# A change to a kernel

A Trainium2 kernel in raw Bass. Each change is traced through the code before it is run; then its result is given, and at the end why.

## The kernel

This version passes the check below. Parts that the changes do not touch are left out, as marked.

~~~python
from contextlib import ExitStack
import concourse.bass as bass
from concourse import mybir
F32 = mybir.dt.float32
F32R = mybir.dt.float32r
I32 = mybir.dt.int32
U32 = mybir.dt.uint32
BF16 = mybir.dt.bfloat16
ALU = mybir.AluOpType
ACT = mybir.ActivationFunctionType
AX = mybir.AxisListType
P = 128
B, T, C = 4, 512, 128
NT = T // P
TT = B * NT
H0, BD, HS = 16, 16, 8
WIN = 64
G = 2
HG = H0 // G
PAD = WIN - 1
TP = PAD + T + 1
JQ = WIN // 4
NG = 8
ORDER = (1, 0, 2, 3)
E0, K0, I0 = 16, 4, 128
LIMIT, ALPHA = 7.0, 1.702
H1, HD = 16, 8
HQ = 4
# ... lines 29 to 33 left out
ROWS = 4 * GROUPS * P
# ... lines 35 to 38 left out
RING = 4
WIDE = 3
BLK = 32
SPAN = BLK + WIN - 1
# ... lines 43 to 55 stand in the diff
SCALE1 = float(C) ** -0.5
# ... lines 57 to 59 left out
    def inc(self, instruction, by=1):
# ... lines 61 to 63 left out
def chain_of(engine, count):
    def link(instruction):
        engine.wait_ge(count.sem, count.inc(instruction))
# ... lines 67 to 81 stand in the diff
    ctx = ExitStack()
    with ctx:
        def sb(name, shape, dt=F32, where=ctx):
            return where.enter_context(nc.sbuf_tensor(name, shape, dt))
# ... lines 86 to 89 left out
        ident = sb("ident", [P, P])
# ... lines 91 to 101 left out
        with ExitStack() as l0:
            first_layer(nc, t_in, l0, sb, psum, sem, ident, ACC, nhalf, stats, mv, rstd, carried)
# ... lines 104 to 136 left out
def first_layer(nc, t_in, l0, sb, psum, sem, ident, ACC, nhalf, stats, mv, rstd, carried):
    x = t_in["L0_attn_x"].rearrange("b t c -> (b t) c").rearrange("(n p) c -> p n c", p=P)
    attT, wcp, route, b2r, d_zero, _ = carried
    xnT = sb("xnT", [P, B, TP], F32, l0)
    rows = sb("rows", [P, TT, XROW], F32, l0)
# ... lines 142 to 151 left out
    goali = sb("goali", [P, NTILE0], U32, l0)
# ... lines 153 to 158 left out
    index = sb("index", [E0, 32], F32, l0)
# ... lines 160 to 162 left out
    wad = sb("wad", [P, G, 2, P], F32, l0)
    PT = sb("PT", [P, WIN], F32, l0)
    lred = sb("lred", [P, 2, 4, 32], F32, l0)
    mz = sb("mz", [P, JQ, WIN], F32, l0)
    bdmg = sb("bdmg", [P, 1], F32, l0)
    bdo = sb("bdo", [P, 1], F32, l0)
    wval = sb("wval", [P, C], F32, l0)
    lones = sb("lones", [P, 4, 32], F32, l0)
# ... lines 171 to 176 stand in the diff
    d_attn_w, d_gate_w, d_mlp_w = sem("d_attn_w"), sem("d_gate_w"), sem("d_mlp_w")
    xs = nc.dram_tensor("xs", [ROWS, C], F32, kind="Internal").ap()
    carried[-1].append(xs)
    band = nc.dram_tensor("band", [NT, P, 32 * P], F32, kind="Internal").ap()
    xs0 = nc.dram_tensor("xs0", [ROWS0, XROW], F32, kind="Internal").ap()
# ... lines 182 to 198 stand in the diff
        wcol = sb("wcol", [P, 2], F32, su)
        wblk = sb("wblk", [P, 2, HG, BD], F32, su)
        rel = sb("rel", [WIN, BD], F32, su)
        relT = sb("relT", [BD, WIN], F32, su)
# ... lines 203 to 209 left out
        bpart = sb("bpart", [P, 4, P], BF16, su)
# ... lines 211 to 217 stand in the diff
        eq = sb("eq", [P, TT, E0], F32, su)
# ... lines 219 to 224 stand in the diff
        xn_ready, tf_ready = sem("xn_ready"), sem("tf_ready")
# ... lines 226 to 229 left out
        def _(sp):
            for b in range(B):
                sp.dma_start(X[:, NT * b:NT * b + NT, :], x[:, NT * b:NT * b + NT, :]).then_inc(d_x[b], 16)
            with nc.allow_non_contiguous_dma(reason="small weights"):
                sp.dma_start(w1r[:], dram_rows(t_in["L0_ffn_mlp1_w"], 0, [[2 * C, I0], [2 * I0 * C, E0], [1, C]])).then_inc(d_mlp_w, 16)
                sp.dma_start(w2r[:], t_in["L0_ffn_mlp2_w"].rearrange("e h i -> h e i")).then_inc(d_mlp_w, 16)
                sp.dma_start(wval[:], t_in["L0_attn_W_val"]).then_inc(d_small, 16)
                for half in range(2):
                    sp.dma_start(wcp[64 * half:64 * half + 64, :, :],
                                 t_in["L0_attn_W_cproj"].rearrange("(g r) n -> r g n", g=G)).then_inc(d_small, 16)
                sp.dma_start(b2r[:], t_in["L0_ffn_mlp2_b"]).then_inc(d_small, 16)
            sp.wait_ge(small_pool, 3)
            zeros = Z[:, ZQ:JQ, :].rearrange("p q t -> p (q t)")
            flat = xs0.rearrange("(p n) c -> p (n c)", p=P)
# ... lines 244 to 249 stand in the diff
            sp.wait_ge(mlp_sb, 8)
            sp.dma_start(w2d.rearrange("e p c -> p e c"), w2T[:]).then_inc(d_small, 16)
        @block.gpsimd
        def _(pool):
            link = chain_of(pool, s_pool)
            link(pool.memset(ident[:], 0.0))
            pool.affine_select(out=ident[:], in_=ident[:], compare_op=ALU.not_equal, fill=1.0, base=0,
                               pattern=[[-1, P]], channel_multiplier=1).then_inc(small_pool, 1)
            link(pool.memset(nhalf[:], -0.5))
            link(pool.memset(ones8[:], 1.0))
            link(pool.affine_select(out=mask8[:], in_=ones8[:], compare_op=ALU.is_ge, fill=0.0, base=0,
# ... lines 261 to 266 stand in the diff
                                    base=-PAD, pattern=[[1, WIN]], channel_multiplier=1))
# ... lines 268 to 280 left out
            pool.tensor_copy(mt2[:], mt[:].rearrange("t (q j) -> t q j", j=4).unsqueeze(2).to_broadcast([WIN, JQ, 32, 4])
                             ).then_inc(small_pool, 1)
# ... lines 283 to 422 left out
        def _(pe):
            def rows(b):
# ... lines 425 to 487 left out
            pe.wait_ge(small_pool, 4)
# ... lines 489 to 496 left out
    items_reduced, banks_free = sem("items_reduced"), sem("banks_free")
    strain_ready, gelu_done, th_ready = sem("strain_ready"), sem("gelu_done"), sem("th_ready")
    tok_turned, tok_moved, h_ready, xg_ready, sig_ready, s_ready, y_ready, y_used = (
        sem(n) for n in ("moe_turned", "moe_moved", "h_ready", "xg_ready", "sig_ready", "s_ready", "y_ready", "y_used"))
    d_scatter, d_w2, goals_ready = sem("d_scatter0"), sem("d_w2_"), sem("goals_ready")
    d_xl, d_ys, d_w1 = ([sem(f"{what}_{n}_") for n in range(2)] for what in ("d_xl", "d_ys", "d_w1"))
    d_yg = (d_parts, d_w2)
# ... lines 504 to 507 left out
    d_in = [[sem(f"d_band_in{k}_{half}") for half in range(2)] for k in range(NT)]
    band_pe, band_act, band_dve, vw_pe, vw_sb, nd_pe, rc_ready, att_ready = (
        sem(n) for n in ("band_pe", "band_act", "band_dve", "vw_pe", "vw_sb", "nd_pe", "rc_ready", "att_ready"))
    wide_zero, side_pe, side_sb = sem("wide_zero"), sem("side_pe"), sem("side_sb")
# ... lines 512 to 518 stand in the diff
            a = ACC[:, t, :]
            ins = v.scalar_tensor_tensor(out=a, in0=yg[k % 2][:, t, :], scalar=gates0[:, k, t:t + 1], in1=a, op0=ALU.mult, op1=ALU.add)
        ins.then_inc(added, 1)
    def gate_values(pool):
        link = chain_of(pool, s_pool)
        for k in range(K0):
            link(pool.tensor_tensor(gt, key, top[:, :, k:k + 1].to_broadcast([P, TT, E0]), ALU.subtract))
            link(pool.tensor_scalar(gt, gt, 0.0, 1.0, ALU.is_equal, ALU.mult))
            link(pool.tensor_tensor(gt, gt, route[:], ALU.mult))
            for w in (8, 4, 2):
                link(pool.tensor_tensor(gt[:, :, 0:w], gt[:, :, 0:w], gt[:, :, w:2 * w], ALU.add))
# ... lines 530 to 543 stand in the diff
                since = attT[0:E0, 0, 1, 2 * I0:2 * I0 + 2 * NTILE0].rearrange("p (n t) -> p n t", n=2)
                own = attT[0:E0, 0, 1, 2 * I0 + 2 * NTILE0:2 * I0 + 3 * NTILE0]
            rest = ring[:, RING - 1, 0]
            halves = ring[:, RING - 1, 1].bitcast(BF16)
            third = rest.rearrange("p b t -> p (b t)").bitcast(BF16)[:, 0:B * T].rearrange("p (b t) -> p b t", b=B)
            parts = (halves[:, :, 0:T], halves[:, :, T:2 * T], third)
            LG = psum(f"LG{g}", [P, 2, 2, T], lp)
            SD = psum(f"SD{g}", [P, 2, T], lp)
            PH = psum(f"PH{g}", [P, T], lp)
            PY = psum(f"PY{g}", [P, 4, C], lp)
            block = lp.enter_context(nc.Block())
# ... lines 555 to 561 stand in the diff
                    if n >= 2:
                        sp.wait_ge(tok_turned, n - 1)
                        sp.wait_ge(goals_ready, n - 1)
                    sp.dma_start(xl[:, n % 2], xs0[4 * P * n:4 * P * n + 4 * P, :].rearrange("(n p) c -> p n c", p=P)).then_inc(d_xl[n % 2], 16)
                def weights1(n):
                    if n >= 2:
                        sp.wait_ge(h_ready, n - 1)
                    for a in range(4):
                        e = sp.value_load(owneri[0:1, 4 * n + a:4 * n + a + 1], min_val=0, max_val=E0 - 1)
                        sp.dma_start(w1s[:, n % 2, a, :], w1d[bass.ds(e, 1), :, :].rearrange("o p i -> p (o i)")).then_inc(d_w1[n % 2], 16)
                def weights2(n):
                    if n:
                        sp.wait_ge(y_ready, n)
# ... lines 575 to 586 stand in the diff
                                     zeros.rearrange("p q t -> p (q t)").rearrange("p (g r) -> p g r", g=NG)).then_inc(d_zero, 16)
                    flat = xs.rearrange("(p n) c -> p (n c)", p=P)
                    span = GROUPS * 4 * C // 4
                    for i in range(4):
# ... lines 591 to 619 stand in the diff
                def goals(n):
                    pool.wait_ge(d_xl[n % 2], 16 * (n // 2 + 1))
                    slots, pairs = xl[:, n % 2, :, C:C + K0], xl[:, n % 2, :, C + K0:XROW]
# ... lines 623 to 625 left out
                    link(pool.tensor_tensor(match[:, :, 0:2], match[:, :, 0:2], match[:, :, 2:4], ALU.add))
# ... lines 627 to 649 stand in the diff
                                                    bounds_check=ROWS0 - 1, oob_is_err=True).then_inc(d_scatter, 16)
                goals(groups[0])
                for n in groups:
# ... lines 653 to 668 stand in the diff
                    if it > 7:
                        return
# ... lines 671 to 677 stand in the diff
                    v.wait_ge(th_ready, Q0 + q + 1)
                    t0 = first_step(4 * q)
                    zq = Z[:, q, t0:T]
# ... lines 681 to 723 left out
                def move_out(n):
                    if n is not None:
                        v.wait_ge(y_ready, n + 1)
                        if n >= 2:
                            v.wait_ge(d_ys[n % 2], 64 * (n // 2))
# ... lines 729 to 735 stand in the diff
                    item(5, it)
                    move_out(before)
# ... lines 738 to 747 left out
                    move_out(A)
# ... lines 749 to 770 stand in the diff
                glu_out(moe_groups(g, 7)[1])
                move_out(moe_groups(g, 7)[1])
                logits(1, 15)
            @block.scalar
            def _(act):
                def gelu(n, it):
# ... lines 777 to 779 left out
                        return
# ... lines 781 to 787 stand in the diff
                    f = 2 * pe_item(g, it, n)
                    tiles = ring[:, slot, 0, :, t0:T]
                    act.wait_ge(sd_ready, f + 1)
                    act.activation(ring[:, slot, 1, 0:2, t0:T], SD[:, :, t0:T], ACT.Gelu).then_inc(sd_taken, 1)
                    act.activation(tiles, tiles, ACT.Gelu)
                    act.wait_ge(sd_ready, f + 2)
                    act.activation(ring[:, slot, 1, 2:4, t0:T], SD[:, :, t0:T], ACT.Gelu).then_inc(gelu_done, 1)
# ... lines 795 to 801 stand in the diff
                                   bias=bdo[:, 0:1], scale=0.5).then_inc(th_ready, 1)
                def sig(n):
                    if n is not None:
                        act.wait_ge(xg_ready, n + 1)
                        act.activation(t2[:], xg[:], ACT.Tanh, scale=ALPHA / 2).then_inc(sig_ready, 1)
                def body(it):
# ... lines 808 to 816 left out
                    gelu(8, it)
# ... lines 818 to 826 stand in the diff
                    body(it)
            @block.tensor
            def _(pe):
                def reduce(n, it):
# ... lines 831 to 835 left out
                    slot, par, t0 = n % RING, q % 2, first_step(j)
                    if n % 4 == 0:
                        pe.wait_ge(banks_free, Q0 + q + 1)
                    pe.wait_ge(gelu_done, N0 + j + 1)
                    for s in range(2):
                        for b in range(B):
                            mm = pe.matmul(LG[32 * b:32 * b + 32, par, s, t0:T], lred[:, s, n % 4, :], ring[:, slot, s, b, t0:T],
                                           start=(n % 4 == 0), stop=(n % 4 == 3))
                    mm.then_inc(items_reduced, 1)
# ... lines 845 to 863 stand in the diff
                                      start=True, stop=False)
                    for i in range(2):
                        for q in range(4):
                            mm = pe.matmul(SD[32 * q:32 * q + 32, i, t0:T], eyes[0:96, 4, :], DS[0:96, q, 2 * half + i, PAD + t0:PAD + T],
                                           start=False, stop=True)
                    mm.then_inc(sd_ready, 1)
                def count():
# ... lines 871 to 884 left out
                def tables():
                    pe.wait_ge(small_dve, 7)
                    pe.matmul(PYf[:, 2 * P:2 * P + NTILE0], b1r[:, 0:2 * I0:2], own[:], start=True, stop=True)
                    pe.matmul(PYf[0:32, 3 * P:3 * P + NTILE0], index[:], own[:], start=True, stop=True).then_inc(small_pe, 1)
# ... lines 889 to 902 left out
                def expert_out(n):
                    if n is not None:
                        pe.wait_ge(s_ready, n + 1)
                        pe.wait_ge(d_w2, 64 * (n + 1))
                        pe.wait_ge(y_used, n)
                        for a in range(4):
                            mm = pe.matmul(PY[:, a, :], xg[:, P * a:P * a + P], w2s[:, a, :], start=True, stop=True)
                        mm.then_inc(y_ready, 1)
                def body(it):
                    A, B_ = moe_groups(g, it)
# ... lines 913 to 919 stand in the diff
                    strain(5, it, 0)
                    turn(B_)
                    strain(5, it, 1)
# ... lines 923 to 934 left out
                    strain(10, it, 0)
                    strain(10, it, 1)
                if g == 0:
# ... lines 938 to 953 stand in the diff
            rc = Z[:, 0, 0:2 * P].rearrange("p (a t) -> p a t", a=2)
            ZT = psum(f"ZT{g}", [P, JQ, P], sm)
            WB = psum(f"WB{g}", [P, 4, 4, P], sm)
            block = sm.enter_context(nc.Block())
            M0 = NT * g
# ... lines 959 to 962 left out
            def parts_of(k):
                return ((0, HALF), (HALF, NG)) if k == 0 else ((0, NG),)
            def scored(k):
# ... lines 966 to 971 stand in the diff
                if k == 0 and part == 0 or 0 < k < NT - 1:
                    return d_out[k], 16 * (g + 1)
                return d_out[NT - 1], 32 * g + (32 if k else 16)
# ... lines 975 to 979 left out
            def read(engine, k, half, only=None):
                engine.wait_ge(wide_zero, (WIDE + 1) * g + min(k, WIDE - 1) + 1)
                if k >= WIDE:
                    engine.wait_ge(band_pe, 8 * (M0 + k - WIDE + 1))
                for part, (f, l) in enumerate(parts_of(k)):
                    if only not in (None, part):
                        continue
                    engine.wait_ge(*written(k, part))
# ... lines 988 to 1003 stand in the diff
                def write(k):
                    for part, (f, l) in enumerate(parts_of(k)):
# ... lines 1006 to 1011 stand in the diff
# ... lines 1012 to 1015 left out
                if g == G - 1:
                    for k in range(2):
# ... lines 1018 to 1023 stand in the diff
                v.tensor_tensor(zh, zh, mz[:], ALU.add).then_inc(zm_ready, 1)
                def weigh(k):
                    m, par = M0 + k, k % 2
# ... lines 1027 to 1030 left out
                    for f, l in parts_of(k):
                        v.tensor_reduce(mx[:, par, 4 * f:4 * l], zt[:, 4 * f:4 * l], AX.XY, ALU.max).then_inc(mx_ready, 1)
                        v.wait_ge(mx_ready, 5 * g + (k + 1 if k else f // HALF) + 1)
                        v.tensor_tensor(diffs[par][:, 4 * f:4 * l], zt[:, 4 * f:4 * l],
                                        mx[:, par, 4 * f:4 * l].unsqueeze(2).unsqueeze(3).to_broadcast([P, 4 * (l - f), JQ, 4]),
                                        ALU.subtract).then_inc(zs_ready, 1)
                def turn(k):
                    if k == 0:
                        v.wait_ge(ex_ready, 5 * g + 5)
                    for i in range(1, 8, 2):
                        v.wait_ge(band_pe, 8 * (M0 + k) + i + 1)
                        v.tensor_copy(wtT[:, 4 * i:4 * i + 4, :], turned(i)).then_inc(band_dve, 1)
# ... lines 1043 to 1048 left out
                def bias(i):
                    v.wait_ge(side_pe, 2 * i + 2)
                    a = ACC[:, NT * i:NT * i + NT, :]
                    v.tensor_tensor(a, a, WB[:, 2], ALU.add).then_inc(side_sb, 1)
                for k in range(NT):
                    weigh(k)
                if g == G - 1:
                    for k in range(2):
                        add_rows(v, k, 0)
# ... lines 1058 to 1063 stand in the diff
                        bias(k)
# ... lines 1065 to 1069 left out
            def _(act):
                def weigh(k):
                    if k >= 2:
                        for part in range(len(parts_of(k - 2))):
                            act.wait_ge(*written(k - 2, part))
                    for f, l in parts_of(k):
                        act.wait_ge(zs_ready, 5 * g + (k + 1 if k else f // HALF) + 1)
                        act.activation(zs[:, k % 2, f:l].rearrange("p g s n -> p g n s"),
                                       diffs[k % 2].rearrange("p (g n) q j -> p g n (q j)", n=4)[:, f:l], ACT.Exp).then_inc(ex_ready, 1)
# ... lines 1079 to 1085 stand in the diff
                def values(k):
                    m, par = M0 + k, k % 2
# ... lines 1088 to 1094 left out
                def turn(k):
                    if k == 0:
                        act.wait_ge(ex_ready, 5 * g + 5)
                    for i in range(0, 8, 2):
                        act.wait_ge(band_pe, 8 * (M0 + k) + i + 1)
                        act.copy(wtT[:, 4 * i:4 * i + 4, :], turned(i)).then_inc(band_act, 1)
# ... lines 1101 to 1104 left out
                act.wait_ge(wide_zero, (WIDE + 1) * (g + 1))
# ... lines 1106 to 1115 stand in the diff
                    m, ti = M0 + k, ORDER[k]
# ... lines 1117 to 1120 left out
                    for q in range(JQ):
                        mm = pe.transpose(scored(k)[:, q, :], Z[:, q, P * ti:P * ti + P], ident[:])
                    mm.then_inc(zt_ready, 1)
# ... lines 1124 to 1130 stand in the diff
                    for n in range(NT):
                        t = NT * (i // 2) + n
                        if i % 2 == 0:
                            mm = pe.transpose(WB[0:E0, 2, n, :], route[:, t, :], ident[:])
                        else:
                            mm = pe.matmul(WB[:, 2, n, :], rtT[:, n, :], b2r[:], start=True, stop=True)
                    mm.then_inc(side_pe, 1)
# ... lines 1138 to 1145 left out
                def turn(k):
                    m, par = M0 + k, k % WIDE
                    for i in range(8):
                        for part, (f, l) in enumerate(parts_of(k)):
                            if i == f:
                                for half in range(2):
                                    pe.wait_ge(*landed(k, part, half))
                        before = max(4 * m + i // 2 - 1, 0)
# ... lines 1154 to 1160 stand in the diff
                    pe.wait_ge(band_act, 4 * m + 4)
# ... lines 1162 to 1186 left out
                values(0)
# ... lines 1188 to 1201 stand in the diff
    attT, wcp, route, b2r, d_zero, (xs,) = carried
    ys = nc.dram_tensor("ys", [ROWS, C], F32, kind="Internal").ap()
# ... lines 1204 to 1247 left out
    with ExitStack() as su:
# ... lines 1249 to 1252 left out
        S = [psum(f"sv{i}", [P, 512], su) for i in range(8)]
        block = su.enter_context(nc.Block())
# ... lines 1255 to 1275 left out
        def _(pool):
# ... lines 1277 to 1295 left out
            def rows(lo, hi, dst):
# ... lines 1297 to 1372 left out
    KS = sb("KS", [P, 2, HQ, T], F32R, l1)
    QS = sb("QS", [P, 2, HQ, T], F32R, l1)
# ... lines 1375 to 1386 left out
    yo = sb("yo", [P, 2, 4, C], F32, l1)
# ... lines 1388 to 1394 left out
    block = l1.enter_context(nc.Block())
# ... lines 1396 to 1437 left out
    for s in range(STAGES):
        for n in range(steps[s]):
            both = len(fronts[s]) > 0 and len(backs[s]) > 0
            for k, tasks in ((0, fronts[s]), (1, backs[s])):
                if n < len(tasks):
                    slot = k if both else n % 2
                    if k == 0 and s == 1 and n % 2 and n < START_STEP - 1:
                        slot = 3
# ... lines 1446 to 1463 left out
    def hi_of(b, name):
        slot = slot_of(b, name)
        return hi[slot if slot < 2 else int(name[1])]
    def pairs_of(b, name):
        slot = slot_of(b, name)
        return SS[:, slot, :, :] if slot < 2 else PHh[:].rearrange("p n a t -> p n (a t)")
    def bank_of(b, name):
        slot = slot_of(b, name)
# ... lines 1472 to 1520 left out
    def _(sp):
# ... lines 1522 to 1525 left out
        def store(n):
            sp.wait_ge(y_out, n + 1)
            sp.dma_start(ys[4 * P * n:4 * P * n + 4 * P, :].rearrange("(n p) c -> p n c", p=P), yo[:, n % 2, :, :]).then_inc(d_yo[n % 2], 16)
# ... lines 1529 to 1543 left out
        for kind, n in pieces:
# ... lines 1545 to 1554 left out
        for half in range(2):
# ... lines 1556 to 1560 left out
    def _(pool):
# ... lines 1562 to 1570 left out
        def ranks():
            pool.wait_ge(gate_ready, 1)
            before, tot = counts[:, 0], counts[:, 1]
# ... lines 1574 to 1609 left out
        def slots(k):
# ... lines 1611 to 1615 left out
        def scatter(k):
            for t in range(TT):
                pool.indirect_dma_start(xs[:, :], bass.IndirectOffsetOnAxis(ap=sloti[:, k, t:t + 1], axis=0), XN[:, t, :], None,
                                        bounds_check=ROWS - 1, oob_is_err=True).then_inc(d_scatter, 16)
# ... lines 1620 to 2123 left out
~~~

## The check

Each version is built for the chip and then run in the instruction-level simulator with its race detector on. The run must end, and the outputs must be finite and agree with the reference within bounds. A version can fail by a data race, a semaphore race, a deadlock, NaN or inf, wrong values, a read of memory that it has not written, or a refusal by the build. The simulator fills memory that was never written with NaN and refuses most reads of bytes that still belong to an earlier tile.

## Change 1, to the kernel above

~~~diff
--- before.py
+++ after.py
@@ -43,13 +43,13 @@
 PE_ITEMS = (1, 2, 4, 5, 7)
 FIRST_PE_ITEMS = (4, 5, 7)
 NPE = len(PE_ITEMS)
-LOOP_PE = 7 * NPE + len(FIRST_PE_ITEMS)
 TILES0 = B * T * K0 // P + E0 - 1
 GROUPS0 = -(-TILES0 // 4)
 NTILE0 = 4 * GROUPS0
 ROWS0 = NTILE0 * P
 ZQ = 12
-MOE_ITS = ((5, 6, 7), (0, 1, 2, 3, 4, 5, 6))
+MOE = ({5: (None, 0), 6: (1, 2), 7: (3, 4)},
+       {**{it: (5 + 2 * it, 6 + 2 * it) for it in range(7)}, 7: (19, None)})
 XROW = C + 2 * K0
 PAIRS0 = B * T * K0
 XZ = -(-NTILE0 * XROW // 2048)
@@ -67,15 +67,13 @@
     return link
 def first_step(j):
     return WIN - 4 - 4 * (j // 4)
-def pe_items(it):
-    return PE_ITEMS if it else FIRST_PE_ITEMS
+def pe_items(g, it):
+    return PE_ITEMS if g or it else FIRST_PE_ITEMS
 def pe_item(g, it, n):
-    return LOOP_PE * g + (NPE * it - NPE + len(FIRST_PE_ITEMS) if it else 0) + pe_items(it).index(n)
+    before = NPE * (8 * g + it) - (NPE - len(FIRST_PE_ITEMS) if g or it else 0)
+    return before + pe_items(g, it).index(n)
 def moe_groups(g, it):
-    if it not in MOE_ITS[g]:
-        return None, None
-    first = 2 * (len(MOE_ITS[0]) * g + MOE_ITS[g].index(it))
-    return first, first + 1
+    return MOE[g].get(it, (None, None))
 def dram_rows(tensor, offset, dims):
     return bass.AP(tensor=tensor.tensor, offset=tensor.offset + offset, ap=dims)
 def build(nc, t_in, out):
@@ -171,6 +169,9 @@
     eyes = sb("eyes", [P, 5, 32], BF16, l0)
     AD = sb("AD", [P, 2, B, TP], F32, l0)
     Z = sb("Z", [P, JQ, T], F32, l0)
+    DSf = sb("DSf", [P, 2 * B * TP], F32, l0)
+    DS = DSf[:].bitcast(BF16).rearrange("p (q b t) -> p q b t", q=4, b=B)
+    yo = rows[:].rearrange("p t x -> p (t x)")[:, 0:8 * C].rearrange("p (a n c) -> p a n c", a=2, n=4)
     d_x = [sem(f"d_x{b}") for b in range(B)]
     ad_pe, ad_sb, d_parts, parts_act, parts_dve = (
         sem(n) for n in ("ad_pe", "ad_sb", "d_parts", "parts_act", "parts_dve"))
@@ -182,17 +183,37 @@
     ys0 = nc.dram_tensor("ys0", [PAIRS0 + ROWS0, C], F32, kind="Internal").ap()
     w1d = nc.dram_tensor("w1d", [E0, P, I0], F32, kind="Internal").ap()
     w2d = nc.dram_tensor("w2d", [E0, P, C], F32, kind="Internal").ap()
+    onesd = nc.dram_tensor("onesd", [3, 4 * B * TP], BF16, kind="Internal").ap()
     d_xs0, d_small = sem("d_xs0"), sem("d_small")
     small_pe, small_act, small_dve, small_pool = sem("small_pe"), sem("small_act"), sem("small_dve"), sem("small_pool")
     s_pool, s_dve = Count(sem("su_pool")), Count(sem("su_dve"))
+    def ones_rows(sp):
+        sp.dma_start(DS[96:99].rearrange("p q b t -> p (q b t)"), onesd[:]).then_inc(d_parts, 16)
+    def clear_edges(pool):
+        pool.memset(DS[0:96, :, :, 0:PAD], 0.0)
+        pool.memset(DS[0:96, :, :, PAD + T:TP], 0.0).then_inc(small_pool, 1)
+    def send_parts(sp, g, parts):
+        for n, ready, count in ((0, parts_act, 1), (1, parts_act, 2), (2, parts_dve, 2)):
+            sp.wait_ge(ready, 2 * g + count)
+            for q in range(4):
+                sp.dma_start(DS[32 * n:32 * n + 32, q, :, PAD:PAD + T], parts[n][32 * q:32 * q + 32]).then_inc(d_parts, 16)
+    def strained(v, tile, j, s):
+        t0 = first_step(j)
+        extra = bdmg[:, 0:1] if s else PT[:, j:j + 1]
+        return v.scalar_tensor_tensor(out=tile[:, s, :, t0:T], in0=AD[:, s, :, j + t0:j + T], scalar=extra,
+                                      in1=AD[:, s, :, PAD + t0:PAD + T], op0=ALU.add, op1=ALU.subtract)
+    def store(pool, n):
+        pool.wait_ge(y_used, n + 1)
+        for a in range(4):
+            pool.indirect_dma_start(ys0[:, :], bass.IndirectOffsetOnAxis(ap=goali[:, 4 * n + a:4 * n + a + 1], axis=0), yo[:, n % 2, a, :],
+                                    None, bounds_check=PAIRS0 + ROWS0 - 1, oob_is_err=True).then_inc(d_ys[n % 2], 16)
     with ExitStack() as su:
-        w1T = sb("w1T", [P, E0, I0], F32, su)
-        w2T = sb("w2T", [P, E0, C], F32, su)
         tT = sb("tT", [P, B, T], F32, su)
         X = sb("X", [P, TT, C], F32, su)
         XN = sb("XN", [P, TT, C], F32, su)
         w1r = sb("w1r", [P, E0, C], F32, su)
         w2r = sb("w2r", [P, E0, C], F32, su)
+        mt2 = sb("mt2", [WIN, JQ, 32, 4], F32, su)
         wdisp = sb("wdisp", [P, G, P], F32, su)
         wdispT = sb("wdispT", [P, G, P], F32, su)
         wrep = sb("wrep", [P, 2, BD], F32, su)
@@ -211,7 +232,6 @@
         mask8 = sb("mask8", [P, HG], F32, su)
         ones8 = sb("ones8", [P, HG], F32, su)
         mt = sb("mt", [WIN, WIN], F32, su)
-        mt2 = sb("mt2", [WIN, JQ, 32, 4], F32, su)
         norms = sb("norms", [P, B, 2, NT], F32, su)
         gsc = sb("gsc", [P, TT, E0], F32, su)
         m8 = sb("m8", [P, TT, 8], F32, su)
@@ -219,6 +239,10 @@
         c0 = sb("c0", [P, TT, E0], F32, su)
         c1 = sb("c1", [P, TT, E0], F32, su)
         small = sb("small", [P, 2, TT], F32, su)
+        onesb = sb("onesb", [P, 3 * 4 * B * TP // P], BF16, su)
+        beyond_ring = sb("beyond_ring", [P, 464], F32, su)
+        w1T = sb("w1T", [P, E0, I0], F32, su)
+        w2T = sb("w2T", [P, E0, C], F32, su)
         S = [psum(f"su{i}", [P, 512], su) for i in range(8)]
         block = su.enter_context(nc.Block())
         mv_ready, norm_ready = sem("mv_ready"), sem("norm_ready")
@@ -244,6 +268,9 @@
             for i in range(XZ):
                 w = min(2048, NTILE0 * XROW - 2048 * i)
                 sp.dma_start(flat[:, 2048 * i:2048 * i + w], zeros[:, 0:w]).then_inc(d_xs0, 16)
+            sp.dma_start(onesd.rearrange("r n -> (r n)").rearrange("(p n) -> p n", p=P), onesb[:]).then_inc(d_xs0, 16)
+            sp.wait_ge(d_xs0, 16 * (XZ + 1))
+            ones_rows(sp)
             sp.wait_ge(d_small, 64)
             sp.wait_ge(mlp_sb, 4)
             sp.dma_start(w1d.rearrange("e p i -> p e i"), w1T[:]).then_inc(d_small, 16)
@@ -261,6 +288,7 @@
                                     pattern=[[-BD, HG]], channel_multiplier=1))
             pool.affine_select(out=mask8[:], in_=mask8[:], compare_op=ALU.is_ge, fill=0.0, base=BD - 1,
                                pattern=[[BD, HG]], channel_multiplier=-1).then_inc(small_pool, 1)
+            pool.memset(onesb[:], 1.0)
             pool.memset(Z[:, ZQ:JQ, :], 0.0).then_inc(small_pool, 1)
             pool.wait_ge(small_pool, 3)
             link(pool.affine_select(out=mt[:], in_=Z[0:WIN, ZQ, 0:WIN], compare_op=ALU.is_ge, fill=MASKED,
@@ -512,7 +540,7 @@
     def fetch(sp, k):
         sp.dma_start(yg[k % 2], ys0[B * T * k:B * T * k + B * T, :].rearrange("(n p) c -> p n c", p=P)).then_inc(d_yg[k % 2], 16)
     def add_rows(v, k, half):
-        v.wait_ge(d_yg[k % 2], (192 * G, 64 * GROUPS0)[k % 2] + 16 * (k // 2 + 1))
+        v.wait_ge(d_yg[k % 2], (208 * G, 64 * GROUPS0)[k % 2] + 16 * (k // 2 + 1))
         if k or half:
             v.wait_ge(added, 2 * k + half)
         for t in range(8 * half, 8 * half + 8):
@@ -530,14 +558,12 @@
             link(pool.tensor_tensor(gates0[:, k, :], gt[:, :, 0], gt[:, :, 1], ALU.add))
     for g in range(G):
         with ExitStack() as lp:
+            ring = sb(f"ring{g}", [P, RING, 2, B, T], F32, lp)
             w1s = sb(f"w1s{g}", [P, 2, 4, I0], F32, lp)
             w2s = sb(f"w2s{g}", [P, 4, C], F32, lp)
             xl = sb(f"xl{g}", [P, 2, 4, XROW], F32, lp)
             xsT, t2 = attT[:, G - 1, 0, :], attT[:, G - 1, 1, :]
             xg = sb(f"xg{g}", [P, T], F32, lp)
-            yo = sb(f"yo{g}", [P, 2, 4, C], F32, lp)
-            ring = sb(f"ring{g}", [P, RING, 2, B, T], F32, lp)
-            DS = sb(f"DS{g}", [P, 4, B, TP], BF16, lp)
             if g == 0:
                 tiles_m, tiles_n = attT[0:E0, 0, 0, 2 * P:3 * P], attT[0:E0, 0, 0, 3 * P:3 * P + NTILE0]
                 tiles, held = attT[0:E0, 0, 0, T - 1:T], attT[0:E0, 0, 0, T - 1 - TT:T - 1]
@@ -555,7 +581,7 @@
             N0 = g * WIN
             Q0 = g * JQ
             PYf = PY[:].rearrange("p n c -> p (n c)")
-            groups = [n for it in MOE_ITS[g] for n in moe_groups(g, it)]
+            groups = [n for it in sorted(MOE[g]) for n in MOE[g][it] if n is not None]
             @block.sync
             def _(sp):
                 def tokens(n):
@@ -575,12 +601,14 @@
                     for a in range(4):
                         e = sp.value_load(owneri[0:1, 4 * n + a:4 * n + a + 1], min_val=0, max_val=E0 - 1)
                         sp.dma_start(w2s[:, a, :], w2d[bass.ds(e, 1), :, :].rearrange("o p c -> p (o c)")).then_inc(d_w2, 16)
-                sp.wait_ge(small_pool, 5 + 2 * g)
-                for n, ready, count in ((0, parts_act, 1), (1, parts_act, 2), (2, parts_dve, 2)):
-                    sp.wait_ge(ready, 2 * g + count)
-                    for q in range(4):
-                        sp.dma_start(DS[32 * n:32 * n + 32, q, :, PAD:PAD + T], parts[n][32 * q:32 * q + 32]).then_inc(d_parts, 16)
+                first, end = groups[0], groups[-1] + 1
+                if g:
+                    tokens(first)
+                    tokens(first + 1)
+                    weights1(first)
                 if g == 0:
+                    send_parts(sp, 0, parts)
+                    sp.wait_ge(small_pool, 5)
                     zeros = Z[:, ZQ:JQ, :]
                     for par in range(NT):
                         sp.dma_start(band[par].rearrange("p (g r) -> p g r", g=NG)[:, :, 4 * WIN:],
@@ -591,29 +619,20 @@
                         sp.dma_start(flat[:, span * i:span * i + span], zeros.rearrange("p q t -> p (q t)")[:, 0:span]).then_inc(d_zero, 16)
                     sp.wait_ge(d_small, 96)
                     sp.wait_ge(small_dve, 8)
-                first, end = groups[0], groups[-1] + 1
-                weights1(first)
+                if g == 0:
+                    weights1(first)
                 weights1(first + 1)
                 weights2(first)
                 if g == 0:
                     sp.wait_ge(d_scatter, 16 * TT * K0)
-                tokens(first)
-                tokens(first + 1)
-                for n in range(first, end, 2):
-                    if n > first:
-                        weights2(n)
+                    tokens(first)
+                    tokens(first + 1)
+                for n in groups:
                     if n + 2 < end:
                         weights1(n + 2)
                         tokens(n + 2)
-                        weights1(n + 3)
-                    weights2(n + 1)
-                    if n + 2 < end:
-                        tokens(n + 3)
-                for n in range(2):
-                    sp.wait_ge(d_ys[n], 64 * (end // 2))
-                if g == G - 1:
-                    fetch(sp, 0)
-                    fetch(sp, 1)
+                    if n + 1 < end:
+                        weights2(n + 1)
             @block.gpsimd
             def _(pool):
                 link = chain_of(pool, s_pool)
@@ -627,23 +646,16 @@
                     link(pool.tensor_tensor(goal[:], match[:, :, 0], match[:, :, 1], ALU.add))
                     link(pool.tensor_tensor(goal[:], goal[:], spare[:, 4 * n:4 * n + 4], ALU.add))
                     pool.tensor_copy(goali[:, 4 * n:4 * n + 4], goal[:]).then_inc(goals_ready, 1)
-                def store(n):
-                    pool.wait_ge(y_used, n + 1)
-                    for a in range(4):
-                        pool.indirect_dma_start(ys0[:, :], bass.IndirectOffsetOnAxis(ap=goali[:, 4 * n + a:4 * n + a + 1], axis=0), yo[:, n % 2, a, :],
-                                                None, bounds_check=PAIRS0 + ROWS0 - 1, oob_is_err=True).then_inc(d_ys[n % 2], 16)
                 if g == 0:
                     pool.sem_inc(items_reduced, RING)
                     pool.sem_inc(banks_free, 2)
-                pool.memset(DS[0:96, :, :, 0:PAD], 0.0)
-                pool.memset(DS[0:96, :, :, PAD + T:TP], 0.0).then_inc(small_pool, 1)
-                pool.memset(DS[96:99], 1.0).then_inc(small_pool, 1)
-                pool.wait_ge(small_pool, 6 + 2 * g)
+                    clear_edges(pool)
+                pool.wait_ge(small_pool, 5 + g)
                 for q in range(JQ - 1 if g else ZQ):
                     pool.memset(Z[:, q, 0:first_step(4 * q)], 0.0)
                 if g == 0:
                     pool.wait_ge(small_dve, 6)
-                    pool.wait_ge(d_xs0, 16 * XZ)
+                    pool.wait_ge(d_xs0, 16 * (XZ + 1))
                     for t in range(TT):
                         for k in range(K0):
                             pool.indirect_dma_start(xs0[:, :], bass.IndirectOffsetOnAxis(ap=sloti[:, t, k:k + 1], axis=0), rows[:, t, :], None,
@@ -653,16 +665,13 @@
                     if n < groups[-1]:
                         goals(n + 1)
                     pool.wait_ge(goals_ready, n + 1)
-                    store(n)
+                    if g or n < groups[-1]:
+                        store(pool, n)
             @block.vector
             def _(v):
                 link = chain_of(v, s_dve)
                 def strain(n, j, s):
-                    slot, t0 = n % RING, first_step(j)
-                    extra = bdmg[:, 0:1] if s else PT[:, j:j + 1]
-                    return v.scalar_tensor_tensor(out=ring[:, slot, s, :, t0:T], in0=AD[:, s, :, j + t0:j + T],
-                                                  scalar=extra, in1=AD[:, s, :, PAD + t0:PAD + T],
-                                                  op0=ALU.add, op1=ALU.subtract)
+                    return strained(v, ring[:, n % RING], j, s)
                 def item(n, it):
                     if n >= 8:
                         n, it = n - 8, it + 1
@@ -671,7 +680,7 @@
                     j = 8 * it + n
                     v.wait_ge(items_reduced, N0 + j + 1)
                     ins = strain(n, j, 0)
-                    if n not in pe_items(it):
+                    if n not in pe_items(g, it):
                         ins = strain(n, j, 1)
                     ins.then_inc(strain_ready, 1)
                 def logits(par, q):
@@ -729,7 +738,7 @@
                         v.tensor_copy(yo[:, n % 2], PY[:]).then_inc(y_used, 1)
                 def body(it):
                     A, B_ = moe_groups(g, it)
-                    before = moe_groups(g, it - 1)[1]
+                    before = moe_groups(g, it - 1)[1] if it else None
                     move_in(A)
                     glu_out(before)
                     item(4, it)
@@ -749,22 +758,21 @@
                     logits(0, 2 * it)
                     item(10, it)
                     item(11, it)
-                v.wait_ge(items_reduced, N0 + 1)
-                strain(0, 0, 0)
-                v.wait_ge(parts_act, 2 * g + 1)
-                v.tensor_tensor(rest, AD[:, 1, :, PAD:PAD + T], parts[0], ALU.subtract).then_inc(parts_dve, 1)
                 if g == 0:
+                    v.wait_ge(items_reduced, 1)
+                    strain(0, 0, 0)
+                    v.wait_ge(parts_act, 1)
+                    v.tensor_tensor(rest, AD[:, 1, :, PAD:PAD + T], parts[0], ALU.subtract).then_inc(parts_dve, 1)
                     expert_tiles()
-                strain(0, 0, 1).then_inc(strain_ready, 1)
-                if g == 0:
+                    strain(0, 0, 1).then_inc(strain_ready, 1)
                     token_slots()
-                v.wait_ge(parts_act, 2 * g + 2)
-                v.tensor_tensor(parts[2], rest, parts[1], ALU.subtract).then_inc(parts_dve, 1)
+                    v.wait_ge(parts_act, 2)
+                    v.tensor_tensor(parts[2], rest, parts[1], ALU.subtract).then_inc(parts_dve, 1)
                 item(1, 0)
                 if g == 0:
                     tile_tables()
                 item(2, 0)
-                v.wait_ge(d_parts, 192 * (g + 1))
+                v.wait_ge(d_parts, 208 * (g + 1))
                 item(3, 0)
                 for it in range(8):
                     body(it)
@@ -781,7 +789,7 @@
                     j, slot = 8 * it + n, n % RING
                     t0 = first_step(j)
                     act.wait_ge(strain_ready, N0 + j + 1)
-                    if n not in pe_items(it):
+                    if n not in pe_items(g, it):
                         tiles = ring[:, slot, :, :, t0:T]
                         act.activation(tiles, tiles, ACT.Gelu).then_inc(gelu_done, 1)
                         return
@@ -795,7 +803,7 @@
                 def tanh(par, q):
                     act.wait_ge(items_reduced, RING + N0 + 4 * q + 4)
                     if (g, q) == (0, ZQ):
-                        act.wait_ge(d_xs0, 16 * XZ)
+                        act.wait_ge(d_xs0, 16 * (XZ + 1))
                         act.wait_ge(d_zero, 128)
                     t0 = first_step(4 * q)
                     act.activation(Z[:, q, t0:T], LG[:, par, 1, t0:T], ACT.Tanh,
@@ -818,9 +826,10 @@
                     gelu(9, it)
                     sig(B_)
                     tanh(1, 2 * it + 1)
-                act.copy(parts[0], AD[:, 1, :, PAD:PAD + T]).then_inc(parts_act, 1)
-                act.wait_ge(parts_dve, 2 * g + 1)
-                act.copy(parts[1], rest).then_inc(parts_act, 1)
+                if g == 0:
+                    act.copy(parts[0], AD[:, 1, :, PAD:PAD + T]).then_inc(parts_act, 1)
+                    act.wait_ge(parts_dve, 1)
+                    act.copy(parts[1], rest).then_inc(parts_act, 1)
                 gelu(0, 0)
                 gelu(1, 0)
                 for it in range(8):
@@ -845,19 +854,19 @@
                 def strain(n, it, half):
                     if n >= 8:
                         n, it = n - 8, it + 1
-                    if it > 7 or n not in pe_items(it):
+                    if it > 7 or n not in pe_items(g, it):
                         return
                     j = 8 * it + n
                     t0 = first_step(j)
                     if half:
                         pe.wait_ge(sd_taken, pe_item(g, it, n) + 1)
-                    elif n != pe_items(it)[0]:
-                        pe.wait_ge(gelu_done, N0 + 8 * it + pe_items(it)[pe_items(it).index(n) - 1] + 1)
+                    elif n != pe_items(g, it)[0]:
+                        pe.wait_ge(gelu_done, N0 + 8 * it + pe_items(g, it)[pe_items(g, it).index(n) - 1] + 1)
                     elif it:
                         pe.wait_ge(gelu_done, N0 + 8 * it - 8 + PE_ITEMS[-1] + 1)
-                    if n == FIRST_PE_ITEMS[0] and it == 0 and half == 0:
-                        pe.wait_ge(small_pool, 6 + 2 * g)
-                        pe.wait_ge(d_parts, 192 * (g + 1))
+                    if n == pe_items(g, 0)[0] and it == 0 and half == 0:
+                        pe.wait_ge(small_pool, 5 + g)
+                        pe.wait_ge(d_parts, 208 * (g + 1))
                     for i in range(2):
                         for q in range(4):
                             pe.matmul(SD[32 * q:32 * q + 32, i, t0:T], eyes[0:99, q, :], DS[0:99, q, 2 * half + i, j + t0:j + T],
@@ -913,7 +922,7 @@
                     reduce(1, it)
                     hidden(A)
                     strain(4, it, 0)
-                    expert_out(moe_groups(g, it - 1)[1])
+                    expert_out(moe_groups(g, it - 1)[1] if it else None)
                     reduce(2, it)
                     strain(4, it, 1)
                     reduce(3, it)
@@ -938,16 +947,26 @@
                     count()
                     starts()
                     tables()
+                strain(1, 0, 0)
+                strain(1, 0, 1)
                 reduce(0, 0)
                 turn(moe_groups(g, 0)[0])
+                strain(2, 0, 0)
+                strain(2, 0, 1)
                 for it in range(8):
                     body(it)
                 expert_out(moe_groups(g, 7)[1])
         with ExitStack() as sm:
+            two = sb(f"wide{g}", [P, 2, NG, P, 4], F32, sm)
+            wide = (two[:, 1], DSf[:, 0:NG * P * 4].rearrange("p (g r n) -> p g r n", g=NG, r=P), two[:, 0])
             vp = sb(f"vp{g}", [P, 2, 8, HG, 32], F32, sm)
             zs = sb(f"zs{g}", [P, 2, NG, WIN, 4], F32, sm)
+            first_item = two[:, 0].rearrange("p g r n -> p (g r n)").rearrange("p (s b t) -> p s b t", s=2, b=B)
+            rest = zs[:, 0].rearrange("p g s n -> p (g s n)").rearrange("p (b t) -> p b t", b=B)
+            halves = zs[:, 1].rearrange("p g s n -> p (g s n)").bitcast(BF16).rearrange("p (b t) -> p b t", b=B)
+            third = zs[:, 0].rearrange("p g s n -> p (g s n)").bitcast(BF16)[:, 0:B * T].rearrange("p (b t) -> p b t", b=B)
+            parts = (halves[:, :, 0:T], halves[:, :, T:2 * T], third)
             rtT = chosen_key[0:E0].rearrange("p a t e -> p (a t e)").rearrange("p (n t) -> p n t", n=NT)
-            wide = sb(f"wide{g}", [P, WIDE, NG, P, 4], F32, sm)
             wtT = sb(f"wtT{g}", [P, 32, P], F32, sm)
             diffs = [wtT[:, 16 * n:16 * n + 16, :].rearrange("p a t -> p (a t)").rearrange("p (n q j) -> p n q j", n=32, j=4) for n in range(2)]
             mx = sb(f"mx{g}", [P, 2, 32], F32, sm)
@@ -966,6 +985,8 @@
                 return WF if k % 2 else ZT[:]
             def turned(i):
                 return banks[i % 4]
+            def sides(k):
+                return (((0,), (1, 2, 3)), ((4,), ()), ((5,), (6,)), ((7,), ()))[k] if g == 0 else ((2 * k,), (2 * k + 1,))
             def summed(k):
                 return ZT[:, 8:12, :] if k % 2 else WB[:, 3]
             def written(k, part):
@@ -988,16 +1009,20 @@
                     for s0 in range(0, 64, BLK):
                         r0 = 64 * half + s0
                         rows = dram_rows(band, (k * P + r0) * 32 * P + 4 * P * f, [[32 * P - 4, BLK], [4 * P, l - f], [1, 4 * SPAN]])
-                        engine.dma_start(wide[r0:r0 + BLK, k % WIDE, f:l, s0:s0 + SPAN, :].rearrange("r g s n -> r g (s n)"), rows
+                        engine.dma_start(wide[k % WIDE][r0:r0 + BLK, f:l, s0:s0 + SPAN, :].rearrange("r g s n -> r g (s n)"), rows
                                          ).then_inc(landed(k, part, half)[0], 16)
             @block.gpsimd
             def _(pool):
+                if g == 0:
+                    store(pool, MOE[0][7][1])
                 for n in range(WIDE):
-                    pool.memset(wide[:, n], 0.0).then_inc(wide_zero, 1)
+                    pool.memset(wide[n], 0.0).then_inc(wide_zero, 1)
                 pool.memset(vp[:], 0.0).then_inc(wide_zero, 1)
                 for k in range(NT):
                     read(pool, k, 1)
                 if g == 0:
+                    pool.wait_ge(band_pe, 8 * (M0 + 2))
+                    clear_edges(pool)
                     gate_values(pool)
             @block.sync
             def _(sp):
@@ -1006,6 +1031,11 @@
                         sp.wait_ge(ex_ready, 5 * g + (k + 2 if k else part + 1))
                         sp.dma_start(band[k].rearrange("p (g r) -> p g r", g=NG)[:, f:l, 0:4 * WIN],
                                      zs[:, k % 2, f:l].rearrange("p g s n -> p g (s n)")).then_inc(written(k, part)[0], 16)
+                if g == G - 1:
+                    for n in range(2):
+                        sp.wait_ge(d_ys[n], 32 * GROUPS0)
+                    fetch(sp, 0)
+                    fetch(sp, 1)
                 write(0)
                 read(sp, 0, 0, 0)
                 write(1)
@@ -1018,6 +1048,10 @@
                         sp.wait_ge(added, 2 * k + 2)
                         fetch(sp, k + 2)
                 read(sp, NT - 1, 0)
+                if g == 0:
+                    sp.wait_ge(band_pe, 8 * (M0 + 2))
+                    ones_rows(sp)
+                    send_parts(sp, 1, parts)
             @block.vector
             def _(v):
                 zh = Z[:, :, 0:WIN]
@@ -1058,6 +1092,16 @@
                         add_rows(v, k, 1)
                 for k in range(NT):
                     turn(k)
+                    if (g, k) == (0, 1):
+                        v.wait_ge(parts_act, 3)
+                        v.tensor_tensor(rest, AD[:, 1, :, PAD:PAD + T], parts[0], ALU.subtract).then_inc(parts_dve, 1)
+                    if (g, k) == (0, 2):
+                        v.wait_ge(parts_act, 4)
+                        v.tensor_tensor(parts[2], rest, parts[1], ALU.subtract).then_inc(parts_dve, 1)
+                    if (g, k) == (0, 3):
+                        strained(v, first_item, 0, 1)
+                        v.wait_ge(ad_sb, 16)
+                        strained(v, first_item, 0, 0).then_inc(strain_ready, 1)
                     divide(k)
                     if g == G - 1:
                         v.wait_ge(added, 2 * max(k, 1) + 2)
@@ -1079,7 +1123,7 @@
                 def side(i):
                     if g < G - 1:
                         act.wait_ge(ad_pe, 8 + i + 1)
-                        act.copy(AD[:, i // 4, i % 4, PAD:PAD + T], WB[:, 2].rearrange("p n t -> p (n t)")).then_inc(ad_sb, 1)
+                        act.copy(AD[:, 1 - i // 4, i % 4, PAD:PAD + T], WB[:, 2].rearrange("p n t -> p (n t)")).then_inc(ad_sb, 1)
                     elif i % 2 == 0:
                         act.wait_ge(side_pe, i + 1)
                         act.copy(rtT, WB[0:E0, 2]).then_inc(side_sb, 1)
@@ -1106,10 +1150,19 @@
                 values(0)
                 for k in range(NT):
                     turn(k)
-                    side(2 * k)
+                    for i in sides(k)[0]:
+                        side(i)
                     if k + 1 < NT:
                         values(k + 1)
-                    side(2 * k + 1)
+                    if (g, k) == (0, 1):
+                        act.wait_ge(ad_sb, 12)
+                        for n in (NT - 2, NT - 1):
+                            act.wait_ge(*written(n, 0))
+                        act.copy(parts[0], AD[:, 1, :, PAD:PAD + T]).then_inc(parts_act, 1)
+                        act.wait_ge(parts_dve, 3)
+                        act.copy(parts[1], rest).then_inc(parts_act, 1)
+                    for i in sides(k)[1]:
+                        side(i)
             @block.tensor
             def _(pe):
                 def weigh(k):
@@ -1124,7 +1177,7 @@
                 def side(i):
                     if g < G - 1:
                         pe.wait_ge(ad_sb, 8 + i)
-                        pe.matmul(WB[:, 2].rearrange("p n t -> p (n t)"), wad[:, 1, i // 4, :], xnT[:, i % 4, PAD:PAD + T],
+                        pe.matmul(WB[:, 2].rearrange("p n t -> p (n t)"), wad[:, 1, 1 - i // 4, :], xnT[:, i % 4, PAD:PAD + T],
                                   start=True, stop=True).then_inc(ad_pe, 1)
                         return
                     pe.wait_ge(side_sb, i)
@@ -1154,7 +1207,7 @@
                         if before:
                             pe.wait_ge(band_dve if i % 2 else band_act, before)
                         for n in range(4):
-                            mm = pe.transpose(turned(i)[:, n, :], wide[:, par, i, :, n], ident[:])
+                            mm = pe.transpose(turned(i)[:, n, :], wide[par][:, i, :, n], ident[:])
                         mm.then_inc(band_pe, 1)
                 def gather(k):
                     m, par = M0 + k, k % 2
@@ -1188,14 +1241,16 @@
                 pe.wait_ge(zs_ready, 5 * g + 5)
                 keep_busy(pe, ZT[:, 0, :], ident, 20)
                 for k in range(NT):
-                    if k == 1:
+                    if k == 1 and g == G - 1:
                         keep_busy(pe, ZT[:, 0, :], ident, 12)
                     turn(k)
-                    side(2 * k)
+                    for i in sides(k)[0]:
+                        side(i)
                     if k + 1 < NT:
                         values(k + 1)
                     gather(k)
-                    side(2 * k + 1)
+                    for i in sides(k)[1]:
+                        side(i)
                 if g == G - 1:
                     keep_busy(pe, ZT[:, 0, :], ident, 7)
 def second_layer(nc, t_in, out, l1, sb, psum, sem, ident, ACC, nhalf, stats, mv, rstd, carried):
~~~

### Trace

1. Hunks in order.
- Constants: `MOE` replaces `MOE_ITS`; `pe_items`, `pe_item`, `moe_groups` take g.
- `DSf`/`DS` move to `l0`; `yo` becomes a view of `rows`; helpers `ones_rows`, `clear_edges`, `send_parts`, `strained`, `store` are added.
- Setup: `w1T`, `w2T` move last, `mt2` earlier; `onesb`, `beyond_ring`, `onesd` are new; `d_xs0` grows by 16.
- `add_rows` base becomes 208*G.
- Loop pass: `ring` is first; SP order is rewritten; the end waits on `d_ys` go; parts and item 0 run there only for g=0.
- PE strains items 1 and 2 before the loop.
- `sm` pass: `two`, `wide` as a tuple, `first_item`, parts in `zs`, `sides`, the moved store, fetches, and sends for g=1.

2. Do the groups cover 0..19? TILES0 = 64+15 = 79, so GROUPS0 = 20. `MOE[0]` gives 0, 1..4; `MOE[1]` gives 5..18 and 19. A lone None appears on the A side (g=0, it=5) and the B side (g=1, it=7). `sig`, `move_out` and `expert_out` test `n is not None`; the bodies of `turn`, `hidden` and `move_in` are left out, though they were already called with None.

3. PE item numbers. For g=0 it=0: 0..2; it=1 starts at 5-2 = 3; g=1 it=0 starts at 40-2 = 38. Pass 0 uses 38 items, so `sd_taken` stands at 38 and `sd_ready` at 76; item 38 waits 39, and ACT waits 77. The counts join.

4. Can the early PE strain deadlock in g=1? `strain(1, 0, 1)` waits `sd_taken` 39, from ACT `gelu(1, 0)`, which waits `strain_ready` 66. DVE `item(1, 0)` waits `items_reduced` 66; that semaphore is 4+64 = 68 after pass 0, so items 1, 2, 3 go. `strain(2, 0, 1)` needs ACT's gelu of item 2 in `body(0)`; the start of that body is left out, but the steady loop has the same order through `strain(10, it, 0)` and `strain(10, it, 1)` before the next body.

5. `d_parts`. Each g has 12 part DMAs and one ones DMA: 13*16 = 208. Waits are 208 and 416; `fetch` then adds 16 over 416, matching `208 * G`. Pass 1's sends start only in `sm` of pass 0, after the waits for 208, and 208 is a full total, so no partial set can meet it.

6. `onesb`: 3*4*4*576/128 = 216 columns. Pool memsets it before the `Z` memset that raises `small_pool` to 3; SP waits 3. `ones_rows` reads DRAM after `d_xs0` reaches 16*(XZ+1), the whole total. The Trainium skill says a DMA's data has landed once the full increment has arrived, which is what this wait asks for.

7. `small_pool`: ident 1, mask8 2, Z 3, mt2 4, edges 5, edges of g=1 6. Waits are `5 + g`. They match. The edges and the parts are disjoint columns of `DS[0:96]`; PE waits on both counts.

8. `yo` inside `rows`: can `move_out(0)` overwrite rows that the scatter still reads? SP issues `tokens` only after `d_scatter` reaches 16*TT*K0, and group 0 follows from tokens. Reuse waits `d_ys[n % 2]` at 64*(n//2): n=6 waits 192, groups 0, 2, 4. Group 4's store now sits in `sm`, waits `y_used` 5, and reads persistent bytes. The final wait is 32*20 = 640 = ten groups of 64. Fetches follow those waits, so `ys0` is complete.

9. SP order. Pass 0: `weights1(0)`, `(1)`, `weights2(0)`, `tokens(0)`, `(1)`; then n=0: `weights1(2)` on `h_ready` 1, `tokens(2)`, `weights2(1)` on `y_ready` 1. A middle n=2: `weights1(4)` needs `hidden(2)`, whose tokens and weights went out at n=0. Pass 1 begins with `tokens(5)` on `tok_turned` 4, already reached; `weights2(5)` waits `y_ready` 5, reached by the last `expert_out(4)`. Last: n=18 issues `weights2(19)`, n=19 nothing. No cycle.

10. `wide[1]` over `DSf`: 4096 of 4608 words. Only k=1 uses it. Writers for g=1 (`clear_edges`, `ones_rows`, `send_parts`) wait `band_pe` 8*(M0+2) = 16, the end of `turn(1)`. They cover partitions 0..98 entirely, which is what PE reads.

11. Parts in `zs`. ACT at k=1 waits `ad_sb` 12 and the completed band writes of k=2 and 3, so both halves of `zs` are free; k=0 and 1 were awaited by `weigh(2)` and `weigh(3)`. `parts_act` 3 → DVE rest, `parts_dve` 3 → ACT `parts_act` 4 → DVE at k=2, `parts_dve` 4. SP waits 3, 4, 4. ACT's wait for `parts_dve` 3 needs only DVE's `turn(1)`, which needs PE's `turn(1)`, earlier than anything ACT holds up. SP's wait for band k=3 depends on exps already run and at most `turn(0)`. Part of `write`'s loop is left out.

12. `sides` for g=0 lists 0..7 once, in the same order on PE and ACT. Sides 0..3 fill `AD[:, 1]` with `wad[:, 1, 1]`, consistent on both engines; 12 = 8+4.

13. Are the DMA sources in `zs` overwritten in the next pass? `two` takes 8192 words, `vp` 4096, `zs` 4096: `zs` covers words 12288..16383, exactly ring slot 3 (4096 words per slot, ring first in its scope). Slot 3 is first written by DVE `item(3, 0)`, after `d_parts` 416. Closed.

14. `first_item` is `two[:, 0]`, words 0..4095, the address of ring slot 0. `wide[2]` was there; DVE's `turn(3)` has waited past `turn(2)` on PE. `strained(.., 1)` reads `AD[:, 1]`, ordered by `parts_act` 3 after `ad_sb` 12; the second waits 16. One `strain_ready` makes 65, ACT's first wait in g=1. The name differs from the later reader, but the bytes were written, over the same range 60..511. Whether the simulator objects to a raw tensor read through a new name cannot be told from these lines.

15. Setup leftovers: `w1T`/`w2T` may still be read by DMA when ring is written. Printed tensors before them come to about 15,300 words with the 464 of `beyond_ring`; ring ends at 16384, and the rest depends on sizes left out. `w1s` writes wait `d_small` 96.

16. Space: `sm` and the loop shrink by about as much as `DSf` adds; `sm` and setup become the largest scopes, each near 82 KB plus 18 KB, against about 100 KB for the old loop. The base is not printed, so no total can be formed.

17. Counts, orders and aliases all close on printed lines. The riskiest new access is ACT reading ring slot 0 in g=1 from bytes written as `first_item`; it is closed by the equal first offsets and `strain_ready` 65. The remaining doubt is `beyond_ring`'s size and space. The forecast is a pass.

Verdict before the run: it passes the check (chance of passing: 75 in 100).

### Result

The version failed with a data race.

~~~text
RaceCondition: Single-core race (core 0)
WRITE(DSf) without proper synchronization with prior op WRITE(DSf) which is Pool instruction #45, but this WRITE is only synchronized with Pool instructions through #44. The current op is SDMA packets on HWDGE queue of SP (qSPDynamicHW) engines 0,1,2,3,4,5,6,7,8,9,10,11,12,13,14,15 (#20 on engine 0).
The two writes touch different bytes of one aligned 4-byte SBUF block, which the hardware read-modify-writes as a unit.
Prior Instruction I-1173 :  PL Memset out=[dt.bfloat16@DSf_set:[[9216, 96], [576, 16], [1, 63]]] mode=Const constant=0 
Current Instruction I-565 :  SP DMACopy wait:S[parts_act]>=1 out=[dt.bfloat16@DSf_set+63:[[9216, 32], [576, 4], [1, 512]]] in=[dt.bfloat16@ring0_set+28672:[[32768, 32], [1024, 4], [1, 512]]] queue=qSPDynamicHW mode=Copy oob_is_err=True cce_op=AluOpType.bypass single_packet=False ant_dge_precooked=False  update:S[d_parts]+=16
~~~

## Why change 1 failed

Another version passed the same check. Against the failing version (the hunks that bear on the fault; 4 others are left out):

~~~diff
--- before.py
+++ after.py
@@ -193,6 +193,7 @@
         pool.memset(DS[0:96, :, :, 0:PAD], 0.0)
         pool.memset(DS[0:96, :, :, PAD + T:TP], 0.0).then_inc(small_pool, 1)
     def send_parts(sp, g, parts):
+        sp.wait_ge(small_pool, 5 + g)
         for n, ready, count in ((0, parts_act, 1), (1, parts_act, 2), (2, parts_dve, 2)):
             sp.wait_ge(ready, 2 * g + count)
             for q in range(4):
@@ -608,7 +610,6 @@
                     weights1(first)
                 if g == 0:
                     send_parts(sp, 0, parts)
-                    sp.wait_ge(small_pool, 5)
                     zeros = Z[:, ZQ:JQ, :]
                     for par in range(NT):
                         sp.dma_start(band[par].rearrange("p (g r) -> p g r", g=NG)[:, :, 4 * WIN:],
~~~

The message names Pool's `pool.memset(DS[0:96, :, :, 0:PAD], 0.0)` in `clear_edges` and the first part DMA in `send_parts`. `PAD` is 63, so in each of a partition's 16 rows the memset writes bf16 elements 0 to 62, bytes 0 to 125. The DMA starts at element 63, byte 126. Bytes 124 to 127 are one aligned word with both writers in it. The right edge is the same: the DMA ends with element 574 and the other memset writes 575, in word 1148 to 1151.

The DMA waits only for `parts_act` 1, which ACT raises without a wait for these memsets; the message finds the DMA ordered behind Pool only through #44. The change had moved `sp.wait_ge(small_pool, 5)` below `send_parts(sp, 0, parts)`. The earlier kernel had `sp.wait_ge(small_pool, 5 + 2 * g)` before its part DMAs.

`sp.wait_ge(small_pool, 5 + g)` as the first line of `send_parts` restores the order for both passes, a cure; the later wait becomes redundant and goes.

The deciding rule is the message's: hardware rewrites the 4-byte block as a unit. If so, a late edge write could restore an old element 63, or the DMA an old element 62. The Trainium skill states exact bytes for DMAs at element-aligned addresses, but not beside a concurrent neighbour, so harm on a chip is unclear; not run.

The trace in hindsight. Step 7 went wrong: "The edges and the parts are disjoint columns of `DS[0:96]`; PE waits on both counts." Ordering of the reader was checked and ordering between the two writers was not; disjoint elements were taken as enough. `PAD = WIN - 1` = 63 is odd and `DS` is bf16, so both seams, bytes 126 and 1150, fall inside a word. The removed wait stood in the diff directly above the removed DMAs, and step 9 went through the SP order without listing it.

Step 10 repeats the error for g=1: `clear_edges` and `send_parts` both wait `band_pe` 16, but nothing orders them against each other. That same pair stood unordered there too; not run, since the first race ended the check. The passing version's wait for `small_pool` 6 orders it.

Step 17's "Counts, orders and aliases all close on printed lines" was false for the order of these two writers. It also called the `first_item` alias closed although step 14 had left open whether bytes written under another name may be read; this run does not test it.

To carry over. When a change moves a semaphore wait past a DMA, compare in bytes the seams with every other writer of that tile: a DMA and an engine write of 2-byte elements meeting at an odd element share a 4-byte SBUF word, and this checker requires an order between them.
